# Gated cross-attention followed by a top-2 mixture-of-experts feed-forward layer

A Trainium2 kernel in raw Bass, and a series of changes to it. Each change is traced through the code, then its result is given.

The kernel runs attention for four batches of 256 tokens, then routes 1024 tokens to eight experts in 24 blocks of 128 rows. SP streams 32 weight quarters through a six-slot ring, `stage`; the scalar engine rounds each into `w_hi`, and Pool or the vector engine subtracts to get `w_lo`, counted by `hi_ready`, `lo_pool` and `lo_dve`. Pool gathers each block's token rows by index and scatters its results; the tensor engine multiplies by `w1`, the scalar engine applies Gelu, and the tensor engine multiplies by `w2`. Blocks alternate between two slots `u`, two blocks to each loop trip. Every hand-over between engines is a semaphore count such as `tr_x`, `h_done`, `gelu_done` or `y_done`.

## The inputs

The reference program's inputs, by name, type and shape:

~~~text
x: float32 [4, 256, 256]
ctx_1024: float32 [4, 256, 128]
g_xattn: float32 [1]
g_ffn: float32 [1]
L0_xattn_Wq: float32 [128, 128]
L0_xattn_bq: float32 [128]
L0_xattn_Wk: float32 [128, 128]
L0_xattn_bk: float32 [128]
L0_ffn_rw1: float32 [256, 128]
L0_ffn_rw2: float32 [128, 8]
L0_ffn_w1: float32 [8, 256, 1024]
L0_ffn_b1: float32 [8, 1024]
L0_ffn_w2: float32 [8, 1024, 256]
L0_ffn_b2: float32 [8, 256]
~~~

## The kernel

This version passes the check below. Parts that the changes do not touch are left out, as marked.

~~~python
import concourse.bass as bass
from concourse import mybir
from contextlib import ExitStack
P = 128
B, L, D = 4, 256, 256
C = 128
TOK = B * L
T = TOK // P
N_EXP, HID, TOPK = 8, 1024, 2
DC = D // P
HC = HID // P
RH = 128
EPS = 1e-5
BLOCKS = (TOPK * TOK + N_EXP + N_EXP * (P - 1)) // P
ROWS_X = 1 + TOK + N_EXP
ZERO_TOKEN = 1 + TOK
SECOND = 2 * TOK
ROWS_Y = SECOND + TOK + 1
SKIP = 8 * TOK
QPE = 4
QUARTERS = QPE * N_EXP
QW = D * HID // P // 2
RING = 6
BIG = 1e30
C_ID, C_UP, C_IOTA = 0, P, 2 * P
C_DESC = 3 * P
C_LT = C_DESC + N_EXP
C_THR = C_LT + N_EXP * N_EXP
C_BLK = C_THR + N_EXP
C_TOK = C_BLK + BLOCKS
C_DUM = C_TOK + T
C_ALL = C_DUM + 1
def flamingo_moe_kernel(nc, x, ctx_in, g_x, g_f, Wq, bq, Wk, bk, rw1, rw2, w1, b1, w2, b2, consts, out):
    F32, F16, BF16, I32 = mybir.dt.float32, mybir.dt.float16, mybir.dt.bfloat16, mybir.dt.int32
    ALU = mybir.AluOpType
    ACT = mybir.ActivationFunctionType
    X = mybir.AxisListType.X
    ctx = ExitStack()
    with ctx:
        def sb(name, shape, dt):
            return ctx.enter_context(nc.sbuf_tensor(name, shape, dt))
        def sem(name):
            return ctx.enter_context(nc.semaphore(name))
        x_table = nc.dram_tensor("x_table", [ROWS_X, 2 * D], F16, kind="Internal").ap()
        y_table = nc.dram_tensor("y_table", [ROWS_Y, D], F32, kind="Internal").ap()
        w_hi = sb("w_hi", [P, QUARTERS, QW], F16)
        w_lo = sb("w_lo", [P, QUARTERS, QW], BF16)
        w1_hi, w1_lo = [w[:, :, :].rearrange("p (e q) n -> p e q n", q=QPE) for w in (w_hi, w_lo)]
        w2_hi, w2_lo = [w[:, :, :].rearrange("p (e j q) (c n) -> p e j (q c) n", j=2, q=2, n=D) for w in (w_hi, w_lo)]
        stage = sb("stage", [P, RING, QW], F32)
        y_in = stage[:, :, :].rearrange("p a (b n) -> p (a b) n", n=D)
        cst = sb("cst", [P, C_ALL], F32)
        xs = sb("xs", [P, T, D], F32)
        lnx = sb("lnx", [P, T, D], F32)
        cf = sb("cf", [P, T, C], F32)
        cfT = sb("cfT", [P, TOK], F32)
        qT = sb("qT", [P, TOK], F32)
        kT = sb("kT", [P, TOK], F32)
        prob = sb("prob", [P, 2, 2, L], F32)
        probT = sb("probT", [P, 2, 2, L], F32)
        lnT = sb("lnT", [P, 2, 2, L], F32)
        split = [v[:, :].bitcast(F16).rearrange("p (u j n) -> p u j n", u=2, j=2)[:, u]
                 for v in (cfT, probT[:, :, :, :].rearrange("p a b n -> p (a b n)")) for u in range(2)]
        xnT = kT[:, :].rearrange("p (u c n) -> p u c n", u=2, c=2)
# ... lines 65 to 68 left out
        b1r = early[0:HC * N_EXP, 4 * C:4 * C + P]
        rw1_s = sb("rw1_s", [P, DC, RH], F32)
        rw2_s = sb("rw2_s", [P, N_EXP], F32)
        b1T = sb("b1T", [P, HC * N_EXP], F32)
        cb = sb("cb", [2 * N_EXP, D], F32)
        bqk = sb("bqk", [P, 2], F32)
        gate = sb("gate", [P, 2], F32)
        tg = sb("tg", [P, 2], F32)
        bns = sb("bns", [P, T, 6], F32)
        mv = sb("mv", [P, T, 2], F32)
# ... lines 79 to 81 left out
        rinv = sb("rinv", [P, T], F32)
        ident16 = sb("ident16", [P, P], F16)
        identb = sb("identb", [P, P], BF16)
        upper16 = sb("upper16", [P, P], F16)
        ones16 = sb("ones16", [P, P], F16)
        iota16 = sb("iota16", [P, P], F16)
        col0 = sb("col0", [P, P], F16)
        te = [P, T, N_EXP]
        tmp = cf[:, :, :].rearrange("p t n -> p (t n)")
        TE = T * N_EXP
# ... lines 92 to 101 left out
        pick = sb("pick", [P, TOPK, T], F32)
        E16 = sb("E16", [P, TOPK, T, N_EXP], F16)
        M16 = sb("M16", [P, 2 * T - 1, N_EXP], F16)
        tot = sb("tot", [P, TOPK, N_EXP], F32)
        nexp = sb("nexp", [P, N_EXP], F32)
# ... lines 107 to 110 left out
        sbase = sb("sbase", [P, N_EXP], F32)
        slot = sb("slot", [P, TOPK * T], I32)
        blk_i = sb("blk_i", [P, TOPK * T], I32)
        r_i = sb("r_i", [P, TOPK * T], I32)
        blk_f = sb("blk_f", [P, TOPK * T], F32)
        r_f = sb("r_f", [P, TOPK * T], F32)
        scol = sb("scol", [P, 1], F32)
        dumb = sb("dumb", [P, BLOCKS], F16)
        oh = lnT[:, :, :, :].rearrange("p a b n -> p (a b n)").bitcast(F16)
        ohb = oh[:, 0:TOPK * T * BLOCKS].rearrange("p (k n) -> p k n", n=BLOCKS)
        ohc = oh[:, TOPK * T * BLOCKS:2 * TOPK * T * BLOCKS].rearrange("p (k n) -> p k n", n=BLOCKS)
        ohr = prob[:, :, :, :].rearrange("p a b n -> p (a b n)").bitcast(F16).rearrange(
            "p (k n) -> p k n", n=P)
        ebf = sb("ebf", [P, BLOCKS], F32)
        eb = sb("eb", [P, BLOCKS], I32)
        gidx = sb("gidx", [P, BLOCKS], I32)
        yidx = sb("yidx", [P, BLOCKS], I32)
        yt1 = sb("yt1", [P, BLOCKS], F32)
        yt2 = sb("yt2", [P, BLOCKS], F32)
        gcol = sb("gcol", [P, 2], I32)
        ycol = sb("ycol", [P, 2], I32)
        held = sb("held", [P, 1], F32)
        z = sb("z", [P, T], F32)
        wk = sb("wk", [P, TOPK, T], F32)
        act_f = sb("act_f", [P, TOPK, N_EXP], F32)
        cat = sb("cat", [P, T, 2 * N_EXP], F32)
        catT = kT[0:2 * N_EXP, :]
        xg = probT[:, :, :, :].rearrange("p a b n -> p (a b n)").bitcast(F16).rearrange(
            "p (u n) -> p u n", u=4)
        xT = cfT[:, 0:2 * D].bitcast(F16).rearrange("p (u n) -> p u n", u=2)
        lnx_flat = lnx[:, :, :].rearrange("p t n -> p (t n)")
        hidden = [lnx_flat[:, 0:HID], lnx_flat[:, HID:2 * HID]]
        h_hi = cf[:, :, :].rearrange("p t n -> p (t n)").bitcast(F16).rearrange(
            "p (u c n) -> p u c n", u=2, c=HC)
        h_lo = lnT[:, :, :, :].rearrange("p a b n -> p (a b n)").bitcast(BF16).rearrange(
            "p (u c n) -> p u c n", u=2, c=HC)
        ysb = qT[:, 2 * L:4 * L].rearrange("p (u n) -> p u n", u=2)
        zrow = lnT[0:N_EXP, 0, 0, :].bitcast(F16)
        bank = [ctx.enter_context(nc.psum_tensor(f"bank{i}", [P, 512], F32)) for i in range(8)]
        ident = cst[:, C_ID:C_ID + P]
# ... lines 151 to 155 left out
        dcode = cst[:, C_DUM:C_DUM + 1]
        in_cst, in_ctx, in_wqk, in_x, in_gate = [sem(n) for n in ("in_cst", "in_ctx", "in_wqk", "in_x", "in_gate")]
        in_router, in_bias = sem("in_router"), sem("in_bias")
        in_w = [sem(f"in_w{r}") for r in range(RING)]
        hi_ready, lo_pool, lo_dve = sem("hi_ready"), sem("lo_pool"), sem("lo_dve")
        v_step = sem("v_step")
        small_ready, zero_ready, zero_sent = sem("small_ready"), sem("zero_ready"), sem("zero_sent")
        var_ready, std_ready, ln_ready = sem("var_ready"), sem("std_ready"), sem("ln_ready")
        tg_ready = sem("tg_ready")
        tr_w, tr_ctx = sem("tr_w"), sem("tr_ctx")
        wT_ready, ctxT_a, ctxT_v = sem("wT_ready"), sem("ctxT_a"), sem("ctxT_v")
        q_done, k_done, q_ready, k_ready = sem("q_done"), sem("k_done"), sem("q_ready"), sem("k_ready")
        energy, max_ready, exp_ready, prob_ready = sem("energy"), sem("max_ready"), sem("exp_ready"), sem("prob_ready")
        tr_ln, lnT_ready, tr_p, probT_ready = sem("tr_ln"), sem("lnT_ready"), sem("tr_p"), sem("probT_ready")
        mixed, x2_ready, xn_ready = sem("mixed"), sem("x2_ready"), sem("xn_ready")
        tr_xn, xnT_ready, rh_done, rh_ready, logits = sem("tr_xn"), sem("xnT_ready"), sem("rh_done"), sem("rh_ready"), sem("logits")
        split_ready, table_sent = sem("split_ready"), [sem("table_sent0"), sem("table_sent1")]
        choice_ready, counted, onehot_ready, codes_done, index_ready = [
            sem(n) for n in ("choice_ready", "counted", "onehot_ready", "codes_done", "index_ready")]
        dlg_ready, elg_ready, cat_ready = sem("dlg_ready"), sem("elg_ready"), sem("cat_ready")
        gcol_ready, ycol_ready = sem("gcol_ready"), sem("ycol_ready")
        gathered = [sem("gathered0"), sem("gathered1")]
        scattered = [sem("scattered0"), sem("scattered1")]
        tr_x, xT_ready, h_done, gelu_done, h_ready, y_done, y_ready = [
            sem(n) for n in ("tr_x", "xT_ready", "h_done", "gelu_done", "h_ready", "y_done", "y_ready")]
        tr_cat, catT_ready, in_cb, in_y, const_done, out_ready, out_sent = [
            sem(n) for n in ("tr_cat", "catT_ready", "in_cb", "in_y", "const_done", "out_ready", "out_sent")]
        def by_dve(q):
            return q % QPE == QPE - 1
        def low_done(q):
            mine = [k for k in range(q + 1) if by_dve(k) == by_dve(q)]
            return (lo_dve if by_dve(q) else lo_pool), len(mine)
        JN = BLOCKS // 2
        block = ctx.enter_context(nc.Block())
        @block.sync
        def _(sp):
# ... lines 192 to 197 left out
            sp.dma_start(cb[N_EXP:2 * N_EXP, :], b2).then_inc(in_bias, 16)
            for q in range(QUARTERS):
                if q >= RING:
                    sp.wait_ge(hi_ready, q - RING + 1)
                    sp.wait_ge(*low_done(q - RING))
                e, half = q // QPE, q % 2
                if q % QPE < 2:
                    src = w1[e, P * half:P * half + P, :]
                    dst = stage[:, q % RING, :]
                else:
                    src = w2[e, HID // 2 * half:HID // 2 * (half + 1), :].rearrange("(c p) n -> p c n", p=P)
                    dst = stage[:, q % RING, :].rearrange("p (c n) -> p c n", n=D)
                sp.dma_start(dst, src).then_inc(in_w[q % RING], 16)
            for u in range(2):
# ... lines 212 to 226 left out
        def _(pool):
            for q in range(QUARTERS):
                if not by_dve(q):
                    pool.wait_ge(hi_ready, q + 1)
                    nc.gpsimd.tensor_tensor(out=w_lo[:, q, :], in0=stage[:, q % RING, :], in1=w_hi[:, q, :],
                                            op=ALU.subtract).then_inc(lo_pool, 1)
            wait = pool.wait_ge
            def hold():
                nc.gpsimd.tensor_tensor(out=held[:, :], in0=cst[:, 0:1], in1=cst[:, 0:1], op=ALU.add)
            def gather(j, u):
                nc.gpsimd.tensor_copy(gcol[:, u:u + 1], gidx[:, bass.ds(2 * j + u, 1)]).then_inc(gcol_ready, 1)
                wait(gcol_ready, 2 * j + u + 1)
                hold()
                nc.gpsimd.indirect_dma_start(
                    out=xg[:, u, :], out_offset=None, in_=x_table,
                    in_offset=bass.IndirectOffsetOnAxis(ap=gcol[:, u:u + 1], axis=0)).then_inc(gathered[u], 16)
            def scatter(j, u):
                wait(y_ready, 2 * j + u + 1)
                nc.gpsimd.tensor_copy(ycol[:, u:u + 1], yidx[:, bass.ds(2 * j + u, 1)]).then_inc(ycol_ready, 1)
                wait(ycol_ready, 2 * j + u + 1)
                hold()
                nc.gpsimd.indirect_dma_start(
                    out=y_table, out_offset=bass.IndirectOffsetOnAxis(ap=ycol[:, u:u + 1], axis=0),
                    in_=ysb[:, u, :], in_offset=None, bounds_check=ROWS_Y - 1,
                    oob_is_err=False).then_inc(scattered[u], 16)
            pool.wait_ge(index_ready, 2)
            pool.wait_ge(in_cst, 16)
            pool.wait_ge(zero_sent, 32)
            for u in range(2):
                pool.wait_ge(table_sent[u], 32)
            for u in range(2):
                gather(0, u)
            def pair(j, first=False, last=False):
                if not last:
                    for u in range(2):
                        wait(tr_x, 2 * j + u + 1)
                        wait(gathered[u], 16 * (j + 1))
                        gather(j + 1, u)
                if not first:
                    if not isinstance(j, int) or j > 1:
                        wait(scattered[1], 16 * (j - 1))
                    scatter(j - 1, 1)
                    wait(scattered[0], 16 * j)
                scatter(j, 0)
            pair(0, first=True)
            pair(1)
            with pool.Fori(2, JN - 1) as j:
                pair(j)
            pair(JN - 1, last=True)
            wait(scattered[1], 16 * (JN - 1))
            scatter(JN - 1, 1)
        @block.scalar
        def _(act):
# ... lines 280 to 282 left out
            act.dma_start(bqk[:, 1:2], bk.rearrange("(p a) -> p a", a=1)).then_inc(in_wqk, 16)
            act.dma_start(gate[:, 0:1], g_x.rearrange("(o a) -> o a", a=1).broadcast_to([P, 1])).then_inc(in_gate, 16)
            act.dma_start(gate[:, 1:2], g_f.rearrange("(o a) -> o a", a=1).broadcast_to([P, 1])).then_inc(in_gate, 16)
            def high(a, b):
                for q in range(a, b):
                    act.wait_ge(in_w[q % RING], 16 * (q // RING + 1))
                    nc.scalar.activation(w_hi[:, q, :], stage[:, q % RING, :], ACT.Copy).then_inc(hi_ready, 1)
            def stds(n):
                act.wait_ge(var_ready, n)
                nc.scalar.activation(rstd[:, :], rstd[:, :], ACT.Sqrt).then_inc(std_ready, 1)
            act.wait_ge(zero_ready, 1)
            act.dma_start(x_table[0:1, :], zrow[0:1, :]).then_inc(zero_sent, 16)
            act.dma_start(x_table[ZERO_TOKEN:ROWS_X, :], zrow).then_inc(zero_sent, 16)
            stds(1)
            act.wait_ge(in_gate, 32)
            nc.scalar.activation(tg[:, :], gate[:, :], ACT.Tanh).then_inc(tg_ready, 1)
            act.wait_ge(tr_ctx, 2)
            nc.scalar.activation(cfT[:, 512:1024], bank[2][:, :], ACT.Copy).then_inc(ctxT_a, 1)
            for h in range(2):
                act.wait_ge(q_done, h + 1)
                nc.scalar.activation(qT[:, 512 * h:512 * h + 512], bank[3 + h][:, :], ACT.Identity,
                                     bias=bqk[:, 0:1]).then_inc(q_ready, 1)
            high(0, 4)
            e_bank = [1, 2, 0, 7]
            def exps(b):
                act.wait_ge(max_ready, b + 1)
                if b >= 2:
                    act.wait_ge(tr_p, b - 1)
                for j in range(2):
                    nc.scalar.activation(prob[:, b % 2, j, :], bank[e_bank[b]][:, L * j:L * j + L], ACT.Exp,
                                         bias=nmax[:, 2 * b + j:2 * b + j + 1],
                                         accum_out=rsum[:, 2 * b + j:2 * b + j + 1]).then_inc(exp_ready, 1)
            def probT_copy(b):
                act.wait_ge(tr_p, b + 1)
                if b >= 2:
                    act.wait_ge(mixed, b - 1)
                nc.scalar.activation(probT[:, b % 2, :, :], bank[e_bank[b]][:, :].rearrange("p (c n) -> p c n", c=2),
                                     ACT.Copy).then_inc(probT_ready, 1)
            exps(0)
            exps(1)
            probT_copy(0)
            exps(2)
            probT_copy(1)
            exps(3)
            high(4, 6)
            probT_copy(2)
            high(6, 7)
            probT_copy(3)
            high(7, 9)
            stds(2)
            for b in range(B):
                act.wait_ge(tr_xn, b + 1)
                if b >= 2:
                    act.wait_ge(rh_done, b - 1)
                nc.scalar.activation(xnT[:, b % 2, :, :], bank[e_bank[b]][:, :].rearrange("p (c n) -> p c n", c=2),
                                     ACT.Copy).then_inc(xnT_ready, 1)
                act.wait_ge(rh_done, b + 1)
                if b >= 2:
                    act.wait_ge(logits, b - 1)
                nc.scalar.activation(rh[:, b % 2, :], bank[3 + b][:, 0:L], ACT.Gelu).then_inc(rh_ready, 1)
            for b in range(B):
                act.wait_ge(split_ready, b + 1)
                act.dma_start(x_table[1 + L * b:1 + L * b + L, :].rearrange("(j p) n -> p j n", p=P),
                              split[b][:, :, :]).then_inc(table_sent[b % 2], 16)
            act.wait_ge(dlg_ready, 1)
            nc.scalar.activation(elg[:, :, :], dlg[:, :, :], ACT.Exp).then_inc(elg_ready, 1)
            high(9, QUARTERS)
            act.wait_ge(index_ready, 2)
            def gelus(j, u):
                i = 2 * j + u
                e = act.value_load(eb[0:1, bass.ds(i, 1)], min_val=0, max_val=N_EXP - 1)
                if not isinstance(j, int) or j:
                    act.wait_ge(h_ready, 4 * i - 4)
                for half in range(2):
                    act.wait_ge(h_done, 2 * i + half + 1)
                    for c in range(4):
                        cc = 4 * half + c
                        last = nc.scalar.activation(hidden[u][:, cc * P:cc * P + P],
                                                    bank[(0 if u == 0 else 6) + half][:, c * P:c * P + P],
                                                    ACT.Gelu, bias=b1T[:, bass.ds(e * HC + cc, 1)])
                    last.then_inc(gelu_done, 1)
            for u in range(2):
# ... lines 365 to 369 left out
        def _(dve):
            steps = [0]
            def step(ins):
                steps[0] += 1
                ins.then_inc(v_step, 1)
                dve.wait_ge(v_step, steps[0])
            def low(q):
                dve.wait_ge(hi_ready, q + 1)
                nc.vector.tensor_tensor(out=w_lo[:, q, :], in0=stage[:, q % RING, :], in1=w_hi[:, q, :],
                                        op=ALU.subtract).then_inc(lo_dve, 1)
            def stats(t0, t1):
                for t in range(t0, t1):
                    last = nc.vector.bn_stats(bns[:, t, :], xs[:, t, :])
                return last
            def variances(last):
                step(last)
                for t in range(T):
                    last = nc.vector.bn_aggr(mv[:, t, :], bns[:, t, :])
                step(last)
                nc.vector.tensor_scalar(rstd[:, :], mv[:, :, 1], EPS, None, ALU.add).then_inc(var_ready, 1)
            def normalise(n, ready):
                dve.wait_ge(std_ready, n)
                step(nc.vector.reciprocal(rstd[:, :], rstd[:, :]))
                for t in range(T):
                    nc.vector.tensor_scalar(lnx[:, t, :], xs[:, t, :], mv[:, t, 0:1], rstd[:, t:t + 1],
                                            ALU.subtract, ALU.mult).then_inc(ready, 1)
# ... lines 396 to 409 left out
            def maxima(b):
                dve.wait_ge(energy, b + 1)
                nc.vector.tensor_reduce(out=nmax[:, 2 * b:2 * b + 2],
                                        in_=bank[e_bank[b]][:, :].rearrange("p (j n) -> p j n", j=2),
                                        axis=X, op=ALU.max, negate=True).then_inc(max_ready, 1)
            def probs(b):
                dve.wait_ge(exp_ready, 2 * b + 2)
                step(nc.vector.reciprocal(rinv[:, 2 * b:2 * b + 2], rsum[:, 2 * b:2 * b + 2]))
                for j in range(2):
                    last = nc.vector.tensor_scalar(prob[:, b % 2, j, :], prob[:, b % 2, j, :],
                                                   rinv[:, 2 * b + j:2 * b + j + 1], None, ALU.mult)
                last.then_inc(prob_ready, 1)
            def lnT_copy(b):
                dve.wait_ge(tr_ln, b + 1)
                if b >= 2:
                    dve.wait_ge(mixed, b - 1)
                nc.vector.tensor_copy(lnT[:, b % 2, :, :], bank[3 + b][:, :].rearrange("p (c n) -> p c n", c=2)
                                      ).then_inc(lnT_ready, 1)
            def residual(b):
                dve.wait_ge(mixed, b + 1)
                if b == 0:
                    dve.wait_ge(tg_ready, 1)
                nc.vector.scalar_tensor_tensor(out=xs[:, 2 * b:2 * b + 2, :],
                                               in0=bank[3 + b][:, :].rearrange("p (j n) -> p j n", j=2),
                                               scalar=tg[:, 0:1], in1=xs[:, 2 * b:2 * b + 2, :],
                                               op0=ALU.mult, op1=ALU.add).then_inc(x2_ready, 1)
            def stats_of(b):
                dve.wait_ge(x2_ready, b + 1)
                return stats(2 * b, 2 * b + 2)
# ... lines 439 to 478 left out
            def e_bc(ap):
                return ap.unsqueeze(1).broadcast_to(te)
            def t_bc(ap):
                return ap.unsqueeze(2).broadcast_to(te)
# ... lines 483 to 546 left out
            code = bank[0][:, 0:BLOCKS]
            nc.vector.tensor_copy(gidx[:, :], code).then_inc(index_ready, 1)
            step(nc.vector.tensor_scalar(yt1[:, :], code, 0.0, float(SKIP), ALU.is_equal, ALU.mult))
            step(nc.vector.tensor_tensor(out=yt2[:, :], in0=yt1[:, :], in1=code, op=ALU.add))
            nc.vector.scalar_tensor_tensor(out=yidx[:, :], in0=bank[0][:, BLOCKS:2 * BLOCKS], scalar=float(SECOND),
                                           in1=yt2[:, :], op0=ALU.mult, op1=ALU.add).then_inc(index_ready, 1)
            dve.wait_ge(elg_ready, 1)
            step(nc.vector.tensor_reduce(out=z[:, :], in_=elg[:, :, :], axis=X, op=ALU.add))
# ... lines 555 to 571 left out
            nc.vector.tensor_tensor(out=cat[:, :, N_EXP:2 * N_EXP], in0=sprod[:, 0, :, :], in1=sprod[:, 1, :, :],
                                    op=ALU.add).then_inc(cat_ready, 1)
            for q in range(3 * QPE - 1, QUARTERS, QPE):
                low(q)
            def xT_copy(j, u):
                i = 2 * j + u
                dve.wait_ge(tr_x, i + 1)
                if not isinstance(j, int) or j:
                    dve.wait_ge(h_done, 2 * i - 2)
                nc.vector.tensor_copy(xT[:, u, :].bitcast(I32),
                                      bank[2 + u][:, 0:D].bitcast(I32)).then_inc(xT_ready, 1)
            def hidden_split(j, u, half):
                i = 2 * j + u
                if half == 0 and (not isinstance(j, int) or j):
                    dve.wait_ge(y_done, i - 1)
                dve.wait_ge(gelu_done, 2 * i + half + 1)
                hs = hidden[u][:, 512 * half:512 * half + 512].rearrange("p (c n) -> p c n", n=P)
                hh, hl = h_hi[:, u, 4 * half:4 * half + 4, :], h_lo[:, u, 4 * half:4 * half + 4, :]
                nc.vector.tensor_copy(hh, hs).then_inc(h_ready, 1)
                dve.wait_ge(h_ready, 4 * i + 2 * half + 1)
                nc.vector.tensor_tensor(out=hl, in0=hs, in1=hh, op=ALU.subtract).then_inc(h_ready, 1)
            def y_copy(j, u):
                i = 2 * j + u
                dve.wait_ge(y_done, i + 1)
                if not isinstance(j, int) or j:
                    dve.wait_ge(scattered[u], 16 * j)
                nc.vector.tensor_copy(ysb[:, u, :], bank[4 + u][:, 0:D]).then_inc(y_ready, 1)
            xT_copy(0, 0)
            xT_copy(0, 1)
            hidden_split(0, 0, 0)
            xT_copy(1, 0)
            hidden_split(0, 0, 1)
            hidden_split(0, 1, 0)
            y_copy(0, 0)
            def pair(j, last=False):
                xT_copy(j, 1)
                hidden_split(j - 1, 1, 1)
                hidden_split(j, 0, 0)
                y_copy(j - 1, 1)
                if not last:
                    xT_copy(j + 1, 0)
                hidden_split(j, 0, 1)
                hidden_split(j, 1, 0)
                y_copy(j, 0)
            with dve.Fori(1, JN - 1) as j:
                pair(j)
            pair(JN - 1, last=True)
            hidden_split(JN - 1, 1, 1)
            y_copy(JN - 1, 1)
            dve.wait_ge(tr_cat, 1)
            for half in range(2):
                nc.vector.tensor_copy(catT[:, 512 * half:512 * half + 512],
                                      bank[half][0:2 * N_EXP, :]).then_inc(catT_ready, 1)
            for t in range(T):
                if t % (T // 2) == 0:
# ... lines 627 to 635 left out
        def _(pe):
            mm, tr = nc.tensor.matmul, nc.tensor.transpose
            e_bank = [1, 2, 0, 7]
            pe.wait_ge(in_cst, 16)
# ... lines 640 to 650 left out
            for h in range(2):
                if h == 0:
                    pe.wait_ge(ctxT_v, 1)
                else:
                    pe.wait_ge(ctxT_a, 1)
                mm(bank[3 + h][:, :], wqkT[:, 0, :], cfT[:, 512 * h:512 * h + 512], start=True, stop=True).then_inc(q_done, 1)
                mm(bank[5 + h][:, :], wqkT[:, 1, :], cfT[:, 512 * h:512 * h + 512], start=True, stop=True).then_inc(k_done, 1)
            def energies(b):
                pe.wait_ge(q_ready, b // 2 + 1)
                pe.wait_ge(k_ready, b // 2 + 1)
                if b == 2:
                    pe.wait_ge(wT_ready, 2)
                for j in range(2):
                    last = mm(bank[e_bank[b]][:, L * j:L * j + L], qT[:, L * b + P * j:L * b + P * j + P],
                              kT[:, L * b:L * b + L], start=True, stop=True)
                last.then_inc(energy, 1)
            def lnT_tr(b):
                pe.wait_ge(ln_ready, 2 * b + 2)
                pe.wait_ge(q_ready, 2)
                pe.wait_ge(k_ready, 2)
                for c in range(2):
                    for j in range(2):
                        last = tr(bank[3 + b][:, L * c + P * j:L * c + P * j + P], lnx[:, 2 * b + j, P * c:P * c + P], ident)
                last.then_inc(tr_ln, 1)
            def probT_tr(b):
                pe.wait_ge(prob_ready, b + 1)
                for c in range(2):
                    for j in range(2):
                        last = tr(bank[e_bank[b]][:, L * c + P * j:L * c + P * j + P], prob[:, b % 2, j, P * c:P * c + P], ident)
                last.then_inc(tr_p, 1)
            def mix(b):
                pe.wait_ge(lnT_ready, b + 1)
                pe.wait_ge(probT_ready, b + 1)
                for j in range(2):
                    for c in range(2):
                        last = mm(bank[3 + b][:, L * j:L * j + L], lnT[:, b % 2, c, P * j:P * j + P],
                                  probT[:, b % 2, c, :], start=(c == 0), stop=(c == 1))
                last.then_inc(mixed, 1)
# ... lines 689 to 703 left out
            def xnT_tr(b):
                pe.wait_ge(xn_ready, 2 * b + 2)
                for c in range(2):
                    for j in range(2):
                        last = tr(bank[e_bank[b]][:, L * c + P * j:L * c + P * j + P], lnx[:, 2 * b + j, P * c:P * c + P], ident)
                last.then_inc(tr_xn, 1)
            def router_hidden(b):
                pe.wait_ge(xnT_ready, b + 1)
                pe.wait_ge(x2_ready, b + 1)
                for c in range(DC):
                    last = mm(bank[3 + b][:, 0:L], rw1_s[:, c, :], xnT[:, b % 2, c, :], start=(c == 0), stop=(c == DC - 1))
                last.then_inc(rh_done, 1)
            def router_logits(b):
                pe.wait_ge(rh_ready, b + 1)
                for j in range(2):
                    t = 2 * b + j
                    last = mm(bank[1][:, t * N_EXP:(t + 1) * N_EXP], rh[:, b % 2, P * j:P * j + P], rw2_s[:, :],
                              start=True, stop=True)
                last.then_inc(logits, 1)
# ... lines 723 to 737 left out
            m2 = M16[:, :, :].rearrange("p t e -> p (t e)")
            mm(bank[2][:, P:2 * P], ones16[:, :], E16[:, :, :, :].rearrange("p k t e -> p (k t e)"), start=True, stop=True)
            mm(bank[2][:, 0:n], upper16[:, :], m2[:, (T - 1) * N_EXP:(2 * T - 1) * N_EXP], start=True, stop=False)
            for s in range(1, T):
                last = mm(bank[2][:, 0:n], ones16[:, :], m2[:, (T - 1 - s) * N_EXP:(2 * T - 1 - s) * N_EXP],
                          start=False, stop=(s == T - 1))
            last.then_inc(counted, 1)
            pe.wait_ge(onehot_ready, 1)
            mm(bank[0][:, 0:BLOCKS], col0[:, :], dumb[:, :], start=True, stop=False)
            for kt in range(TOPK * T):
                pe.wait_ge(onehot_ready, kt + 1)
                mm(bank[0][:, 0:BLOCKS], ohr[:, kt, :], ohc[:, kt, :], start=False, stop=(kt == TOPK * T - 1))
            for kt in range(T, TOPK * T):
                last = mm(bank[0][:, BLOCKS:2 * BLOCKS], ohr[:, kt, :], ohb[:, kt, :], start=(kt == T),
                          stop=(kt == TOPK * T - 1))
            last.then_inc(codes_done, 1)
            pe.wait_ge(index_ready, 2)
            def tokens_tr(j, u):
                pe.wait_ge(gathered[u], 16 * (j + 1))
                for c in range(2 * DC):
                    if c < DC:
                        last = tr(bank[2 + u][:, :].bitcast(F16)[:, P * c:P * c + P], xg[:, u, P * c:P * c + P], ident16[:, :])
                    else:
                        last = tr(bank[2 + u][:, :].bitcast(BF16)[:, P * c:P * c + P],
                                  xg[:, u, P * c:P * c + P].bitcast(BF16), identb[:, :])
                last.then_inc(tr_x, 1)
            def expert_of(i):
                return pe.value_load(eb[0:1, bass.ds(i, 1)], min_val=0, max_val=N_EXP - 1)
            experts = [pe.alloc_register(f"expert_{n}") for n in ("before", "even", "odd")]
            def load_experts(j):
                for k, r in enumerate(experts):
                    pe.load(r, eb[0:1, bass.ds(2 * j - 1 + k, 1)])
            def up(i, u, e, c):
                if c == 0:
                    pe.wait_ge(xT_ready, i + 1)
                xh = xT[:, u, 0:D].rearrange("p (d n) -> p d n", d=DC)
                xl = xT[:, u, D:2 * D].bitcast(BF16).rearrange("p (d n) -> p d n", d=DC)
                o = bank[(0 if u == 0 else 6) + c // 4][:, (c % 4) * P:(c % 4 + 1) * P]
                cs = slice(c * P, (c + 1) * P)
                for d in range(DC):
                    mm(o, w1_hi[:, bass.ds(e, 1), d, cs], xh[:, d, :], start=(d == 0), stop=False)
                    mm(o, w1_hi[:, bass.ds(e, 1), d, cs], xl[:, d, :], start=False, stop=False)
                    last = mm(o, w1_lo[:, bass.ds(e, 1), d, cs], xh[:, d, :], start=False, stop=(d == DC - 1))
                if c % 4 == 3:
                    last.then_inc(h_done, 1)
            def down(i, u, e, c):
                if c % 4 == 0:
                    pe.wait_ge(h_ready, 4 * i + c // 2 + 2)
                o = bank[4 + u][:, 0:D]
                mm(o, h_hi[:, u, c, :], w2_hi[:, bass.ds(e, 1), 1, c, :], start=(c == 0), stop=False)
                mm(o, h_hi[:, u, c, :], w2_lo[:, bass.ds(e, 1), 1, c, :], start=False, stop=False)
                last = mm(o, h_lo[:, u, c, :], w2_hi[:, bass.ds(e, 1), 1, c, :], start=False, stop=(c == HC - 1))
                if c == HC - 1:
                    last.then_inc(y_done, 1)
            tokens_tr(0, 0)
            pe.wait_ge(*low_done(QPE - 1))
            pe.wait_ge(*low_done(QPE - 2))
            tokens_tr(0, 1)
            e0 = expert_of(0)
            for c in range(HC):
                up(0, 0, e0, c)
            pe.wait_ge(*low_done(2 * QPE - 1))
            pe.wait_ge(*low_done(2 * QPE - 2))
            tokens_tr(1, 0)
            e1 = expert_of(1)
            for c in range(HC):
                up(1, 1, e1, c)
                down(0, 0, e0, c)
            pe.wait_ge(*low_done(QUARTERS - 1))
            pe.wait_ge(*low_done(QUARTERS - 2))
            def pair(j, last=False):
                i = 2 * j
                ea, eb_, ec = [pe.snap(r, min_val=0, max_val=N_EXP - 1) for r in experts]
                tokens_tr(j, 1)
                for c in range(HC):
                    up(i, 0, eb_, c)
                    down(i - 1, 1, ea, c)
                if not last:
                    load_experts(j + 1)
                    tokens_tr(j + 1, 0)
                for c in range(HC):
                    up(i + 1, 1, ec, c)
                    down(i, 0, eb_, c)
            load_experts(1)
            with pe.Fori(1, JN - 1) as j:
                pair(j)
            pair(JN - 1, last=True)
            el = expert_of(BLOCKS - 1)
            for c in range(HC):
                down(BLOCKS - 1, 1, el, c)
            pe.wait_ge(cat_ready, 1)
            pe.wait_ge(gelu_done, 2 * BLOCKS)
            pe.wait_ge(xT_ready, BLOCKS)
            for t in range(T):
# ... lines 832 to 835 left out
            for t in range(T):
                o = bank[(6, 7, 2, 3)[t // 2]][:, (t % 2) * D:(t % 2 + 1) * D]
                mm(o, catT[:, P * t:P * t + P], cb[:, :], start=True, stop=False)
                last = mm(o, ident, xs[:, t, :], start=False, stop=True)
                if t % 2:
                    last.then_inc(const_done, 1)
_INS = ['x', 'ctx_1024', 'g_xattn', 'g_ffn', 'L0_xattn_Wq', 'L0_xattn_bq', 'L0_xattn_Wk', 'L0_xattn_bk',
        'L0_ffn_rw1', 'L0_ffn_rw2', 'L0_ffn_w1', 'L0_ffn_b1', 'L0_ffn_w2', 'L0_ffn_b2']
def shape_constants():
# ... lines 845 to 847 left out
    c[:, C_ID:C_ID + P] = np.eye(P)
    c[:, C_UP:C_UP + P] = p[:, None] < p[None, :]
    c[:, C_IOTA:C_IOTA + P] = p[None, :]
    c[:, C_DESC:C_DESC + N_EXP] = N_EXP - np.arange(N_EXP)
    e = np.arange(N_EXP)
    c[:, C_LT:C_LT + N_EXP * N_EXP] = (e[None, :] < e[:, None]).reshape(-1)
    c[:, C_THR:C_THR + N_EXP] = P * (1 + e)
    c[:, C_BLK:C_BLK + BLOCKS] = np.arange(BLOCKS)
# ... lines 856 to 858 left out
def kernel(**inputs):
# ... lines 860 to 865 left out
    for name in _INS:
        a = _np.ascontiguousarray(inputs[name])
        arrays[f"in_{name}"] = a
        args.append(nc.dram_tensor(f"in_{name}", a.shape, _mybir.dt.from_np(a.dtype), kind="ExternalInput").ap())
    a = shape_constants()
    arrays["in_consts"] = a
    args.append(nc.dram_tensor("in_consts", a.shape, _mybir.dt.from_np(a.dtype), kind="ExternalInput").ap())
    args.append(nc.dram_tensor("out_0", (B, L, D), _mybir.dt.float32, kind="ExternalOutput").ap())
# ... lines 874 to 877 left out
~~~

## The check

Each version is built for the chip and then run in the instruction-level simulator with its race detector on. The run must end, and the outputs must be finite and agree with the reference within bounds. A version can fail by a data race (a PSUM bank conflict among them), a semaphore race, a deadlock, NaN or inf, wrong values, a read of memory that it has not written, or a refusal by the build. The simulator fills memory that was never written with NaN and refuses most reads of bytes that still belong to an earlier tile.

## Change 1, to the kernel above

~~~diff
--- before.py
+++ after.py
@@ -302,7 +302,11 @@
                 act.wait_ge(q_done, h + 1)
                 nc.scalar.activation(qT[:, 512 * h:512 * h + 512], bank[3 + h][:, :], ACT.Identity,
                                      bias=bqk[:, 0:1]).then_inc(q_ready, 1)
-            high(0, 4)
+                if h == 0:
+                    high(2, 4)
+            act.wait_ge(in_gate, 32)
+            nc.scalar.activation(tg[:, :], gate[:, :], ACT.Tanh).then_inc(tg_ready, 1)
+            high(4, 6)
             e_bank = [1, 2, 0, 7]
             def exps(b):
                 act.wait_ge(max_ready, b + 1)
@@ -320,27 +324,31 @@
                                      ACT.Copy).then_inc(probT_ready, 1)
             exps(0)
             exps(1)
+            high(6, 7)
             probT_copy(0)
             exps(2)
+            high(7, 9)
             probT_copy(1)
             exps(3)
-            high(4, 6)
+            high(9, 11)
             probT_copy(2)
-            high(6, 7)
+            high(11, 13)
             probT_copy(3)
-            high(7, 9)
+            high(13, 15)
             stds(2)
-            for b in range(B):
+            high(15, 17)
+            def xnT_copy(b):
                 act.wait_ge(tr_xn, b + 1)
                 if b >= 2:
                     act.wait_ge(rh_done, b - 1)
                 nc.scalar.activation(xnT[:, b % 2, :, :], bank[e_bank[b]][:, :].rearrange("p (c n) -> p c n", c=2),
                                      ACT.Copy).then_inc(xnT_ready, 1)
+            def router_gelu(b):
                 act.wait_ge(rh_done, b + 1)
                 if b >= 2:
                     act.wait_ge(logits, b - 1)
                 nc.scalar.activation(rh[:, b % 2, :], bank[3 + b][:, 0:L], ACT.Gelu).then_inc(rh_ready, 1)
-            for b in range(B):
+            def send(b):
                 act.wait_ge(split_ready, b + 1)
                 act.dma_start(x_table[1 + L * b:1 + L * b + L, :].rearrange("(j p) n -> p j n", p=P),
                               split[b][:, :, :]).then_inc(table_sent[b % 2], 16)
~~~

The change spreads the scalar engine's `high` calls over new ranges, adds a second Tanh into `tg`, and turns the loop bodies for `xnT`, `rh` and the table sends into functions. Two things are to be checked: whether `xnT_copy`, `router_gelu` and `send` run for every batch that awaits their increments, and whether each `w_hi` quarter is written once before the `hi_ready` count that announces it.

A `def` issues no instruction. After `high(15, 17)` the scalar stream holds the definitions of `xnT_copy`, `router_gelu` and `send`, and the next thing it issues is `act.wait_ge(dlg_ready, 1)`. So the copies, Gelus and sends no longer stand before that wait, while `router_hidden` waits for `xnT_ready` up to 4 and Pool waits for `table_sent[u]` at 32. That is a fault, but a late one.

The first `high` call that the scalar engine reaches is `high(2, 4)`, behind `q_done` 1. Its first conversion writes quarter 2 and raises `hi_ready` to 1. Every range after it up to the router starts at 4 or higher.

Pool's first instruction is for q = 0. It waits with `pool.wait_ge(hi_ready, q + 1)`, so for 1, and then reads `in1=w_hi[:, q, :]`, which is quarter 0. The count announces quarter 2, and nothing has written quarter 0. This comes before the first `exps`, so before the router matters. Pool reads `w_hi` bytes that were never written.

Verdict: it reads memory that it has not written, or goes out of bounds.

Result: the version read memory that it had not written, or went out of bounds.

~~~text
RuntimeError: Attempt to read data for sbuf tensor w_hi (id: 6) accessed memory that's uninitialized
~~~

## Change 2, to the kernel above

~~~diff
--- before.py
+++ after.py
@@ -48,6 +48,10 @@
         w1_hi, w1_lo = [w[:, :, :].rearrange("p (e q) n -> p e q n", q=QPE) for w in (w_hi, w_lo)]
         w2_hi, w2_lo = [w[:, :, :].rearrange("p (e j q) (c n) -> p e j (q c) n", j=2, q=2, n=D) for w in (w_hi, w_lo)]
         stage = sb("stage", [P, RING, QW], F32)
+        w1_words = [w[:, :, :].bitcast(mybir.dt.int32).rearrange("p (e q) n -> p e (q n)", q=QPE) for w in (w_hi, w_lo)]
+        w1f = stage[:, 0:4, :].rearrange("p (u h) n -> p u h n", u=2)
+        w1f_hi = [w1f[:, u, 0, :].bitcast(F16).rearrange("p (d n) -> p d n", d=DC) for u in range(2)]
+        w1f_lo = [w1f[:, u, 1, :].bitcast(BF16).rearrange("p (d n) -> p d n", d=DC) for u in range(2)]
         y_in = stage[:, :, :].rearrange("p a (b n) -> p (a b) n", n=D)
         cst = sb("cst", [P, C_ALL], F32)
         xs = sb("xs", [P, T, D], F32)
@@ -173,6 +177,7 @@
         choice_ready, counted, onehot_ready, codes_done, index_ready = [
             sem(n) for n in ("choice_ready", "counted", "onehot_ready", "codes_done", "index_ready")]
         dlg_ready, elg_ready, cat_ready = sem("dlg_ready"), sem("elg_ready"), sem("cat_ready")
+        w1_fetched = sem("w1_fetched")
         gcol_ready, ycol_ready = sem("gcol_ready"), sem("ycol_ready")
         gathered = [sem("gathered0"), sem("gathered1")]
         scattered = [sem("scattered0"), sem("scattered1")]
@@ -596,6 +601,13 @@
                 if not isinstance(j, int) or j:
                     dve.wait_ge(scattered[u], 16 * j)
                 nc.vector.tensor_copy(ysb[:, u, :], bank[4 + u][:, 0:D]).then_inc(y_ready, 1)
+            def fetch_w1(i, u):
+                e = dve.value_load(eb[0:1, bass.ds(i, 1)], min_val=0, max_val=N_EXP - 1)
+                if not isinstance(i, int) or i > 3:
+                    dve.wait_ge(h_done, 2 * i - 2)
+                for h in range(2):
+                    nc.vector.tensor_copy(w1f[:, u, h, :].bitcast(I32).unsqueeze(1),
+                                          w1_words[h][:, bass.ds(e, 1), 0:QW]).then_inc(w1_fetched, 1)
             xT_copy(0, 0)
             xT_copy(0, 1)
             hidden_split(0, 0, 0)
@@ -606,11 +618,14 @@
             def pair(j, last=False):
                 xT_copy(j, 1)
                 hidden_split(j - 1, 1, 1)
+                fetch_w1(2 * j + 1, 1)
                 hidden_split(j, 0, 0)
                 y_copy(j - 1, 1)
                 if not last:
                     xT_copy(j + 1, 0)
                 hidden_split(j, 0, 1)
+                if not last:
+                    fetch_w1(2 * j + 2, 0)
                 hidden_split(j, 1, 0)
                 y_copy(j, 0)
             with dve.Fori(1, JN - 1) as j:
@@ -763,21 +778,27 @@
                 last.then_inc(tr_x, 1)
             def expert_of(i):
                 return pe.value_load(eb[0:1, bass.ds(i, 1)], min_val=0, max_val=N_EXP - 1)
-            experts = [pe.alloc_register(f"expert_{n}") for n in ("before", "even", "odd")]
+            experts = [pe.alloc_register(f"expert_{n}") for n in ("before", "even")]
             def load_experts(j):
                 for k, r in enumerate(experts):
                     pe.load(r, eb[0:1, bass.ds(2 * j - 1 + k, 1)])
             def up(i, u, e, c):
                 if c == 0:
                     pe.wait_ge(xT_ready, i + 1)
+                    if e is None:
+                        pe.wait_ge(w1_fetched, 2 * i - 2)
                 xh = xT[:, u, 0:D].rearrange("p (d n) -> p d n", d=DC)
                 xl = xT[:, u, D:2 * D].bitcast(BF16).rearrange("p (d n) -> p d n", d=DC)
                 o = bank[(0 if u == 0 else 6) + c // 4][:, (c % 4) * P:(c % 4 + 1) * P]
                 cs = slice(c * P, (c + 1) * P)
                 for d in range(DC):
-                    mm(o, w1_hi[:, bass.ds(e, 1), d, cs], xh[:, d, :], start=(d == 0), stop=False)
-                    mm(o, w1_hi[:, bass.ds(e, 1), d, cs], xl[:, d, :], start=False, stop=False)
-                    last = mm(o, w1_lo[:, bass.ds(e, 1), d, cs], xh[:, d, :], start=False, stop=(d == DC - 1))
+                    if e is None:
+                        wh, wl = w1f_hi[u][:, d, cs], w1f_lo[u][:, d, cs]
+                    else:
+                        wh, wl = w1_hi[:, bass.ds(e, 1), d, cs], w1_lo[:, bass.ds(e, 1), d, cs]
+                    mm(o, wh, xh[:, d, :], start=(d == 0), stop=False)
+                    mm(o, wh, xl[:, d, :], start=False, stop=False)
+                    last = mm(o, wl, xh[:, d, :], start=False, stop=(d == DC - 1))
                 if c % 4 == 3:
                     last.then_inc(h_done, 1)
             def down(i, u, e, c):
@@ -807,16 +828,16 @@
             pe.wait_ge(*low_done(QUARTERS - 2))
             def pair(j, last=False):
                 i = 2 * j
-                ea, eb_, ec = [pe.snap(r, min_val=0, max_val=N_EXP - 1) for r in experts]
+                ea, eb_ = [pe.snap(r, min_val=0, max_val=N_EXP - 1) for r in experts]
                 tokens_tr(j, 1)
                 for c in range(HC):
-                    up(i, 0, eb_, c)
+                    up(i, 0, None, c)
                     down(i - 1, 1, ea, c)
                 if not last:
                     load_experts(j + 1)
                     tokens_tr(j + 1, 0)
                 for c in range(HC):
-                    up(i + 1, 1, ec, c)
+                    up(i + 1, 1, None, c)
                     down(i, 0, eb_, c)
             load_experts(1)
             with pe.Fori(1, JN - 1) as j:
~~~

The change has the vector engine copy each chosen expert's `w1` words into two `w1f` slots of `stage`, which `up` reads from block 2 on. Two things are to be checked: whether `w1_fetched` reaching `2 * i - 2` means block `i`'s own slot has been filled, and whether the ring's readers of `stage` and writers of `w_lo` have finished before the first `fetch_w1`.

Each `fetch_w1` adds 2 to `w1_fetched`. The vector engine's first call is `fetch_w1(2 * j + 1, 1)` at j = 1: block 3, slot 1. `up` for block 2 waits for 2 * 2 - 2 = 2, which those two copies satisfy, and then reads slot 0, `w1f[:, 0]`, which is `stage[:, 0:2, :]`. The first call that fills slot 0 is `fetch_w1(4, 0)`, and it waits for `h_done` 6, which needs block 2's own `up`. So block 2 always reads an unfilled slot. The calls total 21, giving 42 increments, so block 23's wait for 44 would starve too, but much later.

The ring has finished by then. `xT_copy(1, 1)` precedes the first fetch and waits for `tr_x` 4, from a transpose that the tensor engine issues after `lo_dve` 8 and `lo_pool` 24.

Slot 0 therefore still holds fp32 quarters 30 and 31. Read as fp16, the low half of each word is mantissa bits, and patterns whose five exponent bits are all ones are inf or NaN. The matmul takes such weights from `stage`.

Verdict: it produces NaN or inf.

Result: the version produced NaN or inf.

~~~text
NonfiniteError: stage has 256 nan elements, 1.5625%
~~~

## Change 3, to the kernel above

This one passes the check and is taken as given; later changes start from it.

~~~diff
--- before.py
+++ after.py
@@ -48,6 +48,10 @@
         w1_hi, w1_lo = [w[:, :, :].rearrange("p (e q) n -> p e q n", q=QPE) for w in (w_hi, w_lo)]
         w2_hi, w2_lo = [w[:, :, :].rearrange("p (e j q) (c n) -> p e j (q c) n", j=2, q=2, n=D) for w in (w_hi, w_lo)]
         stage = sb("stage", [P, RING, QW], F32)
+        w1_words = [w[:, :, :].bitcast(mybir.dt.int32).rearrange("p (e q) n -> p e (q n)", q=QPE) for w in (w_hi, w_lo)]
+        w1f = stage[:, 0:4, :].rearrange("p (u h) n -> p u h n", u=2)
+        w1f_hi = [w1f[:, u, 0, :].bitcast(F16).rearrange("p (d n) -> p d n", d=DC) for u in range(2)]
+        w1f_lo = [w1f[:, u, 1, :].bitcast(BF16).rearrange("p (d n) -> p d n", d=DC) for u in range(2)]
         y_in = stage[:, :, :].rearrange("p a (b n) -> p (a b) n", n=D)
         cst = sb("cst", [P, C_ALL], F32)
         xs = sb("xs", [P, T, D], F32)
@@ -130,6 +134,7 @@
         gcol = sb("gcol", [P, 2], I32)
         ycol = sb("ycol", [P, 2], I32)
         held = sb("held", [P, 1], F32)
+        warm = sb("warm", [P, 1], F32)
         z = sb("z", [P, T], F32)
         wk = sb("wk", [P, TOPK, T], F32)
         act_f = sb("act_f", [P, TOPK, N_EXP], F32)
@@ -173,6 +178,7 @@
         choice_ready, counted, onehot_ready, codes_done, index_ready = [
             sem(n) for n in ("choice_ready", "counted", "onehot_ready", "codes_done", "index_ready")]
         dlg_ready, elg_ready, cat_ready = sem("dlg_ready"), sem("elg_ready"), sem("cat_ready")
+        w1_fetched = sem("w1_fetched")
         gcol_ready, ycol_ready = sem("gcol_ready"), sem("ycol_ready")
         gathered = [sem("gathered0"), sem("gathered1")]
         scattered = [sem("scattered0"), sem("scattered1")]
~~~

## Change 4, on top of change 3

~~~diff
--- before.py
+++ after.py
@@ -134,7 +134,6 @@
         gcol = sb("gcol", [P, 2], I32)
         ycol = sb("ycol", [P, 2], I32)
         held = sb("held", [P, 1], F32)
-        warm = sb("warm", [P, 1], F32)
         z = sb("z", [P, T], F32)
         wk = sb("wk", [P, TOPK, T], F32)
         act_f = sb("act_f", [P, TOPK, N_EXP], F32)
@@ -602,21 +601,34 @@
                 if not isinstance(j, int) or j:
                     dve.wait_ge(scattered[u], 16 * j)
                 nc.vector.tensor_copy(ysb[:, u, :], bank[4 + u][:, 0:D]).then_inc(y_ready, 1)
+            def fetch_w1(i, u):
+                e = dve.value_load(eb[0:1, bass.ds(i, 1)], min_val=0, max_val=N_EXP - 1)
+                if not isinstance(i, int) or i > 3:
+                    dve.wait_ge(h_done, 2 * i - 2)
+                for h in range(2):
+                    nc.vector.tensor_copy(w1f[:, u, h, :].bitcast(I32).unsqueeze(1),
+                                          w1_words[h][:, bass.ds(e, 1), 0:QW]).then_inc(w1_fetched, 1)
             xT_copy(0, 0)
             xT_copy(0, 1)
             hidden_split(0, 0, 0)
             xT_copy(1, 0)
             hidden_split(0, 0, 1)
+            dve.wait_ge(*low_done(QUARTERS - 2))
+            dve.wait_ge(lo_dve, N_EXP)
+            fetch_w1(2, 0)
             hidden_split(0, 1, 0)
             y_copy(0, 0)
             def pair(j, last=False):
                 xT_copy(j, 1)
                 hidden_split(j - 1, 1, 1)
+                fetch_w1(2 * j + 1, 1)
                 hidden_split(j, 0, 0)
                 y_copy(j - 1, 1)
                 if not last:
                     xT_copy(j + 1, 0)
                 hidden_split(j, 0, 1)
+                if not last:
+                    fetch_w1(2 * j + 2, 0)
                 hidden_split(j, 1, 0)
                 y_copy(j, 0)
             with dve.Fori(1, JN - 1) as j:
@@ -769,21 +781,27 @@
                 last.then_inc(tr_x, 1)
             def expert_of(i):
                 return pe.value_load(eb[0:1, bass.ds(i, 1)], min_val=0, max_val=N_EXP - 1)
-            experts = [pe.alloc_register(f"expert_{n}") for n in ("before", "even", "odd")]
+            experts = [pe.alloc_register(f"expert_{n}") for n in ("before", "even")]
             def load_experts(j):
                 for k, r in enumerate(experts):
                     pe.load(r, eb[0:1, bass.ds(2 * j - 1 + k, 1)])
             def up(i, u, e, c):
                 if c == 0:
                     pe.wait_ge(xT_ready, i + 1)
+                    if e is None:
+                        pe.wait_ge(w1_fetched, 2 * i - 2)
                 xh = xT[:, u, 0:D].rearrange("p (d n) -> p d n", d=DC)
                 xl = xT[:, u, D:2 * D].bitcast(BF16).rearrange("p (d n) -> p d n", d=DC)
                 o = bank[(0 if u == 0 else 6) + c // 4][:, (c % 4) * P:(c % 4 + 1) * P]
                 cs = slice(c * P, (c + 1) * P)
                 for d in range(DC):
-                    mm(o, w1_hi[:, bass.ds(e, 1), d, cs], xh[:, d, :], start=(d == 0), stop=False)
-                    mm(o, w1_hi[:, bass.ds(e, 1), d, cs], xl[:, d, :], start=False, stop=False)
-                    last = mm(o, w1_lo[:, bass.ds(e, 1), d, cs], xh[:, d, :], start=False, stop=(d == DC - 1))
+                    if e is None:
+                        wh, wl = w1f_hi[u][:, d, cs], w1f_lo[u][:, d, cs]
+                    else:
+                        wh, wl = w1_hi[:, bass.ds(e, 1), d, cs], w1_lo[:, bass.ds(e, 1), d, cs]
+                    mm(o, wh, xh[:, d, :], start=(d == 0), stop=False)
+                    mm(o, wh, xl[:, d, :], start=False, stop=False)
+                    last = mm(o, wl, xh[:, d, :], start=False, stop=(d == DC - 1))
                 if c % 4 == 3:
                     last.then_inc(h_done, 1)
             def down(i, u, e, c):
@@ -813,16 +831,16 @@
             pe.wait_ge(*low_done(QUARTERS - 2))
             def pair(j, last=False):
                 i = 2 * j
-                ea, eb_, ec = [pe.snap(r, min_val=0, max_val=N_EXP - 1) for r in experts]
+                ea, eb_ = [pe.snap(r, min_val=0, max_val=N_EXP - 1) for r in experts]
                 tokens_tr(j, 1)
                 for c in range(HC):
-                    up(i, 0, eb_, c)
+                    up(i, 0, None, c)
                     down(i - 1, 1, ea, c)
                 if not last:
                     load_experts(j + 1)
                     tokens_tr(j + 1, 0)
                 for c in range(HC):
-                    up(i + 1, 1, ec, c)
+                    up(i + 1, 1, None, c)
                     down(i, 0, eb_, c)
             load_experts(1)
             with pe.Fori(1, JN - 1) as j:
~~~

The change drops `warm` and has the vector engine copy each block's `w1` words into `w1f` slots, from block 2 before the loop, for `up` to read. Two things are to be checked: whether the `w1_fetched` and `h_done` thresholds order each slot's fill and reads without deadlock, and whether the waits before `fetch_w1(2, 0)` cover all earlier use of `stage` and writes of `w_lo`.

The fetches run in block order: `fetch_w1(2, 0)`, then two for each j = 1 to 10, then block 23. That is 22 calls and 44 increments, and block i's copies are increments 2i-3 and 2i-2, so a wait for `2 * i - 2` covers its own slot. Refilling waits for `h_done` 2i-2; each `up` block adds 2, so blocks 0 to i-2 have finished, the slot's last reader included.

No circle closes. Before `fetch_w1(2j+1, 1)`, `hidden_split(j - 1, 1, 1)` already needed `gelu_done` 4j, hence `h_done` 4j; before `fetch_w1(2j+2, 0)` the same holds at 4j+2. The transposes those steps need, and the `down` that `y_copy` needs, precede the waiting `up` on the tensor engine.

Before `fetch_w1(2, 0)` the vector engine waits for `lo_pool` 24 and `lo_dve` 8, all 32 subtractions. The one for quarter 31 waited for `hi_ready` 32, and each conversion waited for its load, so ring loads, `stage` readers and `w_lo` writers are done. Copying halves as int32 moves the same bytes, as the Trainium skill's VectorE page states.

Verdict: it passes the check.

Result: the version passed the check.
